# A change to a kernel

A Trainium2 kernel in raw Bass. Each change is traced through the code before it is run; then its result is given, and at the end why.

## The kernel

This version passes the check below. Parts that the changes do not touch are left out, as marked.

~~~python
from contextlib import ExitStack
import numpy as np
import concourse.bass as bass
from concourse import mybir
from concourse.alu_op_type import AluOpType as ALU
F32 = mybir.dt.float32
F32R = mybir.dt.float32r
BF16 = mybir.dt.bfloat16
I32 = mybir.dt.int32
U32 = mybir.dt.uint32
ACT = mybir.ActivationFunctionType
AX = mybir.AxisListType
B, LQ, C = 32, 112, 256
LKV, CTX = 375, 192
H, DK = 16, 64
HD = H * DK
P = 128
NP = B // 2
KT, KR = 3, LKV // 3
LKE = LKV + 1
NJ = HD // P
HB = H // 2
HP = H // 2
HALF = HP // 2
NS = 4
CT = CTX - P
EPS = 1e-5
SCALE = DK ** -0.5
E, FF = 8, 512
TOK = B * LQ
CAP = TOK // P * P
assert CAP == TOK
STRIDE = CAP + P
NT = (2 * TOK + E * (P - 1)) // P
assert NT % 4 == 3
IDLE = NT - 2 * TOK // P
FJ = FF // P
W = C + 2
def ahead(odd, s):
    first = [("K", 2 * s), ("V", ((0, 2), (1, 0), (1, 2))[s]) if s < 3 else ("K", 7)]
    if odd:
        second = [("K", 2 * s + 1), ("q", s)] if s < 3 else [("q", s)]
    else:
        second = [("K", 2 * s + 1), ("q", HALF + s)] if s < 3 else [("xT", 0)]
    third = {0: [], 1: [("V", (1, 1))], 2: [("V", (0, 0))], 3: [("V", (0, 1))]}[s]
    if not odd:
        third = {2: [("q", 7)], 3: [("xT", 1)]}.get(s, []) + third
    return [(odd, s, part, kind, a) for part, items in enumerate((first, second, third)) for kind, a in items]
PAIR = [it for odd in (0, 1) for s in range(NS) for it in ahead(odd, s)]
assert len(PAIR) % 2 == 0 and [it[3] for it in PAIR[-2:]] == ["q", "V"]
START = [(1, -1, 0, kind, a) for kind, a in (
    ("xT", 0), ("xT", 1), ("K", 0), ("K", 1), ("K", 2), ("K", 3), ("q", 0), ("q", 1), ("V", (0, 0)),
    ("K", 4), ("K", 5), ("q", 2), ("K", 6), ("K", 7), ("q", 3), ("V", (0, 1)))]
assert len(START) % 2 == 0
LAST = [it for it in PAIR if it[3] != "xT" and not (it[0] and (it[3] in "Kq" or it[4] in ((0, 0), (0, 1))))]
def n_split(items):
    return sum(it[3] != "V" for it in items)
class Ahead:
    def __init__(self, i):
        self.items = START if i is None else LAST if isinstance(i, int) and i == NP - 1 else PAIR
        k = 0 if i is None else i
        base = 0 if i is None else 1
        self.first = i is None
# ... lines 64 to 66 left out
        self.bank0 = base * len(START) % 2
    def at(self, odd, step):
        return [[k for k, it in enumerate(self.items) if it[:3] == (odd, step, part)] for part in range(3)]
    def find(self, odd, kind, a):
        return [k for k, it in enumerate(self.items) if (it[0], it[3], it[4]) == (odd, kind, a)][0]
    def bank(self, k):
        return (self.bank0 + k) % 2
    def made(self, k):
        return self.n0 + k + 1
    def split(self, k):
        return self.split0 + n_split(self.items[:k + 1])
    def values(self, k):
        return self.v0 + k + 1 - n_split(self.items[:k + 1])
    def split_in_pair_before(self, odd, kind, a):
        k = [n for n, it in enumerate(PAIR) if (it[0], it[3], it[4]) == (odd, kind, a)][0]
        return self.split0 - n_split(PAIR[k + 1:])
def known(v):
    return isinstance(v, int)
def there(v, end):
    return not known(v) or 0 <= v < end
def over_pairs(eng, body, first=1, end=NP - 1, tail=True):
    for i in range(first):
        body(i)
# ... lines 90 to 93 left out
    if tail:
        body(NP)
def over_tiles(eng, body):
    body(0)
    with eng.Fori(1, NT // 4) as i:
        body(i)
    body(NT // 4)
def dram_at(t, b):
    return t[b] if known(b) else t[bass.ds(b, 1)].rearrange("o q c -> (o q) c")
def attention_and_experts(nc, x, ctx_in, Wq, Wkv, Wproj, bproj, gate_w, gate_up_w, down_w, out):
    tokens = out[0:TOK, :].rearrange("(b q) c -> b q c", q=LQ)
    bins = nc.dram_tensor("bins", [E * STRIDE + IDLE * P, W], F32).ap()
    with ExitStack() as stack:
        base = (nc.sbuf_base + 63) // 64 * 64
        size = (nc.sbuf_usable_end - base) // 64 * 64 - 64
        stack.enter_context(nc.sbuf_tensor("arena", [P, size // 4], F32))
        place = {"at": base + 64}
        def sb(name, shape, dt):
            bytes_ = int(np.prod(shape[1:])) * (2 if dt == BF16 else 4)
            t = nc.alloc_sbuf_tensor_at(name, shape, dt, offset=place["at"])
            place["at"] += (bytes_ + 31) // 32 * 32
            assert place["at"] <= base + size, name
            return t
        def sem(name):
            return stack.enter_context(nc.semaphore(name))
        ident = sb("ident", [P, P], F32)
        before = sb("before", [LQ, LQ], BF16)
        ones = sb("ones", [LQ, P], BF16)
        iota_e = sb("iota_e", [P, E], F32)
        le_mask = sb("le_mask", [P, E, E], F32)
# ... lines 124 to 126 left out
        tile_row = sb("tile_row", [P, NT], I32)
        tile_expert = sb("tile_expert", [P, NT + 5], I32)
        dest = sb("dest", [LQ, 2], F32)
        dest_now = sb("dest_now", [P, 4], I32)
        share_now = sb("share_now", [P, 4], F32)
        wgu_at = place["at"]
        raw = sb("raw", [P, 2, 2 * 2 * FF], F32)
        shared_from = place["at"]
        WqH = sb("WqH", [P, 2, HD], F32R)
        WqL = sb("WqL", [P, 2, HD], F32R)
        WkH, WkL, WkT, WkU = (sb(f"Wk{n}", [P, HD], F32R) for n in "HLTU")
        WvH, WvL, WvT, WvU = (sb(f"Wv{n}", [P, HD], F32R) for n in "HLTU")
        K_h = sb("K_h", [P, NJ, LKE], F32R)
        K_l = sb("K_l", [P, NJ, LKE], F32R)
        q_h = sb("q_h", [P, NJ, 2 * LQ], F32R)
        q_l = sb("q_l", [P, NJ, 2 * LQ], F32R)
        V = sb("V", [KR, KT, HD], F32)
        prob = sb("prob", [LQ, 4, LKV], F32)
        probT = sb("probT", [KR, 4, KT * LQ], F32)
        x_sb = sb("x_sb", [LQ, 2, C], F32)
        expert_bytes = 2 * 2 * 2 * FF * 4
        assert place["at"] <= shared_from + (E - 1) * expert_bytes
        place["at"] = shared_from + (E - 1) * expert_bytes
        WpH = sb("WpH", [P, NJ, C], F32R)
        WpL = sb("WpL", [P, NJ, C], F32R)
        gw = sb("gw", [P, 2, E], F32)
        bias = sb("bias", [LQ, C], F32)
        neg_max = sb("neg_max", [LQ, 4], F32)
        row_sum = sb("row_sum", [LQ, 2, HB], F32)
        inv_sum = sb("inv_sum", [LQ, HB], F32)
        inv_wide = sb("inv_wide", [LQ, HB * DK], F32)
# ... lines 158 to 191 left out
        y_sb = sb("y_sb", [P, 2, 2, LKV], F32)
# ... lines 193 to 218 left out
        t_tc = sb("t_tc", [P, NT, E], F32)
        e_of = sb("e_of", [P, NT], F32)
        prev = sb("prev", [P, NT], F32)
        within = sb("within", [P, NT], F32)
        banks = [stack.enter_context(nc.psum_tensor(f"bank{k}", [P, 512], F32)) for k in range(8)]
        S_ps, A_ps, O_ps, C_ps = banks[0:4], banks[4:6], banks[6], banks[7]
        gate_ps, up_ps, hT_ps, hidT_ps = banks[0:2], banks[2:4], banks[4], banks[5]
        down_ps = banks[6:8]
        raw_in = [sem(f"raw_in{k}") for k in range(2)]
        small_in = sem("small_in")
        consts = sem("consts")
        passed = sem("passed")
        w_hi, w_lo = sem("w_hi"), sem("w_lo")
        wp_done = sem("wp_done")
        y_in = [sem(f"y_in{k}") for k in range(2)]
# ... lines 234 to 236 left out
        made = sem("made")
        hi_done, lo_done = sem("hi_done"), sem("lo_done")
        v_done = sem("v_done")
# ... lines 240 to 271 left out
        y_store = [sem("y_store0"), sem("y_store1")]
        N_CONSTS = 18
        N_PLAN = 13
        block = stack.enter_context(nc.Block())
        def load_expert(eng, e):
            eng.dma_start(Wgu[:, e, 1].bitcast(F32), gate_up_w[e].rearrange("(k p) n -> p k n", p=P)).then_inc(wgu_raw[e], 16)
        @block.sync
        def _(sp):
            assert shared_from == wgu_at + 4 * 2 * 2 * 2 * FF
            def load_y(b, slot):
                cols = ctx_in[b:b + 1] if known(b) else ctx_in[bass.ds(b, 1)]
                cols = cols.rearrange("o c n -> (o c) n")
                sp.dma_start(y_sb[:, slot, 0, :], cols[0:P]).then_inc(y_in[slot], 16)
                sp.dma_start(y_sb[0:CT, slot, 1, :], cols[P:CTX]).then_inc(y_in[slot], 16)
                sp.dma_start(y_sb[CT:P, slot, 1, :], cols[P:CTX]).then_inc(y_in[slot], 16)
            def load_x(pair):
                rows = x[bass.ds(2 * pair, 2)] if not known(pair) else x[2 * pair:2 * pair + 2]
                sp.dma_start(x_sb[:], rows.rearrange("b q c -> q b c")).then_inc(x_in, 16)
            blocks = bins[0:E * STRIDE, :].rearrange("(e n p) w -> n p e w", e=E, p=P)
            def prefill(k, slot):
                rows = blocks[k:k + 1] if known(k) else blocks[bass.ds(k, 1)]
                sp.dma_start(rows.rearrange("o p e w -> (o p) e w"),
                             pad_rows[:].unsqueeze(1).to_broadcast([P, E, W])).then_inc(prefilled[slot], 16)
            sp.sem_inc(x2_out[1], 16)
            load_y(0, 0)
            sp.dma_start(raw[:, 0, :], Wkv[0:P, :]).then_inc(raw_in[0], 16)
            load_x(0)
            sp.dma_start(raw[0:CT, 1, :], Wkv[P:CTX, :]).then_inc(raw_in[1], 16)
            sp.dma_start(raw[CT:P, 1, :], Wkv[P:CTX, :]).then_inc(raw_in[1], 16)
            load_y(1, 1)
            sp.dma_start(gw[:], gate_w.rearrange("(k p) e -> p k e", p=P)).then_inc(small_in, 16)
            sp.dma_start(bias[:], bproj.rearrange("(o c) -> o c", o=1).to_broadcast([LQ, C])).then_inc(small_in, 16)
            sp.wait_ge(w_lo, 3)
            sp.dma_start(raw[:, 0, :], Wq.rearrange("(k p) n -> p k n", p=P)).then_inc(raw_in[0], 16)
            sp.wait_ge(w_lo, 4)
            sp.dma_start(raw[:, 1, :], Wproj.rearrange("(k p) n -> p k n", p=P)).then_inc(raw_in[1], 16)
            sp.wait_ge(y_lo, 1)
            sp.wait_ge(yB_lo, 1)
            load_y(2, 0)
            sp.wait_ge(xn_done, 2)
            load_x(1)
            sp.wait_ge(y_lo, 2)
# ... lines 314 to 317 left out
                         pad_rows[:].unsqueeze(1).to_broadcast([P, IDLE, W])).then_inc(idle_out, 16)
            for k in range(2):
                prefill(k, k)
            def pair(i):
                a = Ahead(i)
                if known(i) and i == NP - 2:
                    sp.wait_ge(w_lo, 5)
                    sp.wait_ge(wp_done, 2)
                    load_expert(sp, 0)
                    sp.dma_start(Wd[:, 0:early].rearrange("p e k n -> p (e k) n"),
                                 down_w[0:early].rearrange("e (k p) n -> p (e k) n", p=P)).then_inc(wd_early, 16)
                for odd in (0, 1):
                    b = 2 * i + odd
                    if there(b, B):
                        if not known(b) or b >= 2:
                            sp.wait_ge(xb_done, b - 1)
                        sp.dma_start(x_res[:, odd, :], dram_at(x, b)).then_inc(xres_in[odd], 16)
                    if known(i) and i == NP - 1 and odd:
                        sp.wait_ge(made, a.made(a.find(0, "q", 7)))
                        load_expert(sp, 1)
                        sp.wait_ge(made, a.made(a.find(0, "K", HP - 1)))
                        load_expert(sp, 2)
                    if there(b - 1, B):
                        sp.wait_ge(x2_done, b)
                        sp.dma_start(dram_at(tokens, b - 1), x2[:, 1 - odd, :]).then_inc(x2_out[1 - odd], 16)
                    if not known(i) or i + 2 < NP:
                        sp.wait_ge(y_lo, b + 3)
                        sp.wait_ge(yB_lo, b + 3)
                        load_y(b + 4, odd)
                    if odd and (not known(i) or i + 2 < NP):
                        sp.wait_ge(xn_done, 2 * (i + 2))
                        load_x(i + 2)
                    if known(i) and i == NP - 1 and odd:
                        sp.wait_ge(made, a.n0 + len(a.items))
                        load_expert(sp, 3)
                        sp.dma_start(Wd[:, early:E].rearrange("p e k n -> p (e k) n"),
                                     down_w[early:E].rearrange("e (k p) n -> p (e k) n", p=P)).then_inc(wd_in, 16)
                    if there(b + 2, STRIDE // P):
                        sp.wait_ge(prefilled[odd], 16 * (i + 1))
                        prefill(b + 2, odd)
# ... lines 358 to 366 left out
            def load_rows(t, slot):
                r = sp.value_load(tile_row[0:1, t:t + 1] if known(t) else tile_row[0:1, bass.ds(t, 1)],
                                  min_val=0, max_val=E * STRIDE + (IDLE - 1) * P)
                sp.dma_start(h_in[:, slot, :], bins[bass.ds(r, P), :]).then_inc(h_in_ld[slot], 16)
# ... lines 371 to 384 left out
        def _(pool):
# ... lines 386 to 412 left out
            def norm_x(pair):
                pool.wait_ge(ag1, 2 * pair + 2)
                pool.sem_inc(passed, 1)
                pool.tensor_scalar(std1[:, :, 0], mv1[:, :, 1], EPS, None, ALU.add).then_inc(eps1, 1)
                pool.wait_ge(eps1, pair + 1)
                pool.tensor_tensor(std1[:, :, 1], std1[:, :, 0], minus_half[:, 0:2], ALU.pow).then_inc(rs1, 1)
                if not known(pair) or pair > 0:
                    a = Ahead(pair - 2 if not known(pair) or pair > 1 else None)
                    pool.wait_ge(made, a.made(a.find(int(a.first), "xT", 1)))
                pool.wait_ge(rs1, pair + 1)
                pool.sem_inc(passed, 1)
                for r in range(2):
                    pool.tensor_scalar(xn[:, r, :], x_sb[:, r, :], mv1[:, r, 0:1], std1[:, r, 1:2],
                                       ALU.subtract, ALU.mult).then_inc(xn_done, 1)
            norm_x(0)
            wp_hi, wp_lo = (t[:].rearrange("p k n -> p (k n)") for t in (WpH, WpL))
            pool.wait_ge(raw_in[1], 48)
            pool.tensor_copy(wp_hi, raw[:, 1, :]).then_inc(wp_done, 1)
            pool.wait_ge(wp_done, 1)
            pool.tensor_tensor(wp_lo, raw[:, 1, :], wp_hi.bitcast(F32), ALU.subtract).then_inc(wp_done, 1)
            def scatter(b, slot, blocks_before):
                pool.wait_ge(row_done, b + 1)
                pool.wait_ge(hn_twin, b + 1)
                pool.wait_ge(kept, 2 * b + 2)
                even, odd = ((b + 2) // 2, (b + 1) // 2) if known(b) else blocks_before
                pool.wait_ge(prefilled[0], 16 * (min(even, 15) if known(b) else even))
                if not known(b) or b >= 1:
                    pool.wait_ge(prefilled[1], 16 * (min(odd, 14) if known(b) else odd))
                pool.sem_inc(passed, 1)
                for k in range(2):
                    pool.indirect_dma_start(bins, bass.IndirectOffsetOnAxis(ap=bin_row[:, slot, k:k + 1], axis=0),
                                            hn[:, slot, k, :], None).then_inc(scattered[slot], 16)
            def lo_of_expert(e):
                pool.tensor_tensor(Wgu[:, e, 1], Wgu[:, e, 1].bitcast(F32), Wgu[:, e, 0].bitcast(F32),
                                   ALU.subtract).then_inc(wgu_ready, 1)
            def split_expert(e):
                pool.wait_ge(wgu_raw[e], 16)
# ... lines 450 to 452 left out
            def split_O(n, half, b):
# ... lines 454 to 458 left out
                lo = OT_l[:, HALF * half:HALF * half + HALF, :].rearrange("p j q -> p (j q)")
                pool.tensor_copy(hi, O_now[:]).then_inc(OT_hi, 1)
                pool.wait_ge(OT_hi, n + 1)
                pool.tensor_tensor(lo, O_now[:], hi.bitcast(F32), ALU.subtract).then_inc(OT_lo, 1)
            def split_y(b, slot, free):
                pool.wait_ge(y_in[slot], 48 * (b // 2 + 1) if known(b) else 48 * free[0])
                if known(b) and b == 1:
                    pool.wait_ge(y_lo, 1)
# ... lines 467 to 475 left out
            def pair(i):
                a = Ahead(i) if there(i, NP) else None
                for odd in (0, 1):
                    b = 2 * i + odd
                    if there(b - 1, B):
                        split_O(2 * b - 1, 1, b - 1)
                    if there(b, B):
                        pool.wait_ge(xres_in[odd], 16 * (i + 1))
                        if known(b) and b == 0:
                            pool.wait_ge(small_in, 32)
                        if not known(b) or b >= 2:
                            pool.wait_ge(x2_done, b - 1)
                        pool.tensor_tensor(x_bias[:, odd, :], x_res[:, odd, :], bias[:], ALU.add).then_inc(xb_done, 1)
                    if known(i) and i == NP - 1 and odd:
                        split_expert(1)
                    if there(b - 1, B):
                        pool.wait_ge(ag2, b)
                        pool.sem_inc(passed, 1)
                        pool.tensor_scalar(std2[:, 0:1], mv2[:, 1:2], EPS, None, ALU.add).then_inc(eps2, 1)
                        pool.wait_ge(eps2, b)
                        pool.tensor_tensor(std2[:, 1:2], std2[:, 0:1], minus_half[:, 0:1], ALU.pow).then_inc(rs2, 1)
                        if not known(b) or b >= 3:
                            pool.wait_ge(scattered[1 - odd], 32 * (i - 1 + odd))
                        pool.wait_ge(rs2, b)
                        pool.sem_inc(passed, 1)
                        for k, signal in enumerate((hn_done, hn_twin)):
                            pool.tensor_scalar(hn[:, 1 - odd, k, 0:C], x2[:, 1 - odd, :], mv2[:, 0:1], std2[:, 1:2],
                                               ALU.subtract, ALU.mult).then_inc(signal, 1)
                    if there(b - 2, B):
                        scatter(b - 2, odd, (i, i - 1 + odd))
                    if known(i) and i == NP - 1 and odd:
                        split_expert(2)
                    if there(b, B):
                        split_O(2 * b, 0, b)
                    if there(b, B) and (not known(i) or i + 1 < NP):
                        split_y(b + 2, odd, (i + 2, a.made(a.find(odd, "V", (1, 2)))))
                    if not odd and (not known(i) or i + 1 < NP):
                        norm_x(i + 1)
                    if known(i) and i == NP - 1 and not odd:
                        split_expert(0)
# ... lines 516 to 518 left out
            def four_tiles(i):
                for k in range(4):
                    t = 4 * i + k
                    if there(t - 1, NT):
# ... lines 523 to 527 left out
                        pool.indirect_dma_start(
                            out, bass.IndirectOffsetOnAxis(ap=dest_now[:, (k + 3) % 4:(k + 3) % 4 + 1], axis=0),
                            y_out[:, (k + 1) % 2, :], None, compute_op=ALU.add).then_inc(y_store[(k + 1) % 2], 16)
            over_tiles(pool, four_tiles)
        @block.scalar
        def _(act):
            def hi_of_weight(dst, slot, cols, loads, scale=1.0):
                act.wait_ge(raw_in[slot], 16 * loads)
                nc.scalar.mul(dst, raw[:, slot, cols], scale).then_inc(w_hi, 1)
            def evacuate(a, k):
                odd, step, part, kind, arg = a.items[k]
                src = A_ps[a.bank(k)]
                act.wait_ge(made, a.made(k))
                if kind == "V":
                    half, t = arg
                    nc.scalar.copy(V[:, t, half * 512:half * 512 + 512], src[0:KR, :]).then_inc(v_done, 1)
                elif kind == "K":
                    nc.scalar.copy(K_h[:, arg, :], src[:, 0:LKE]).then_inc(hi_done, 1)
                elif kind == "q":
                    nc.scalar.copy(q_h[:, arg, :], src[:, 0:2 * LQ]).then_inc(hi_done, 1)
                else:
                    nc.scalar.copy(xT_h[:, :, arg * LQ:arg * LQ + LQ],
                                   src[:, 0:2 * LQ].rearrange("p (k q) -> p k q", k=2)).then_inc(hi_done, 1)
            def hi_of_experts(first, end):
                for e in range(first, end):
                    act.wait_ge(wgu_raw[e], 16)
                    nc.scalar.copy(Wgu[:, e, 0], Wgu[:, e, 1].bitcast(F32)).then_inc(wgu_hi, 1)
            a = Ahead(None)
            act.wait_ge(y_in[0], 48)
            nc.scalar.copy(yA_h[:, 0, 0:LKV], y_sb[:, 0, 0, :]).then_inc(y_hi, 1)
            nc.scalar.copy(yB[:, 0, 0:LKV], y_sb[:, 0, 1, :]).then_inc(y_hi, 1)
            k_cols, v_cols = slice(0, HD), slice(HD, 2 * HD)
            hi_of_weight(WkH[:], 0, k_cols, 1)
            hi_of_weight(WkT[:], 1, k_cols, 2)
            hi_of_weight(WvH[:], 0, v_cols, 1)
            hi_of_weight(WvT[:], 1, v_cols, 2)
            evacuate(a, 0)
            evacuate(a, 1)
            hi_of_weight(WqH[:].rearrange("p k n -> p (k n)"), 0, slice(0, 2 * HD), 2, SCALE)
            for k in range(2, len(a.items)):
                evacuate(a, k)
            def weights_of(b, s, j):
                head = 4 * s + j
                act.wait_ge(max_done, H * b + head + 1)
                nc.scalar.activation(prob[:, j, :], S_ps[j][0:LQ, 0:LKV], ACT.Exp, bias=neg_max[:, j:j + 1],
                                     accum_out=row_sum[:, head // HB, head % HB:head % HB + 1]).then_inc(exp_done, 1)
            def turned(b, s, j):
                act.wait_ge(probT_made, H * b + 4 * s + j + 1)
                nc.scalar.copy(probT[:, j, :], S_ps[j][0:KR, 0:KT * LQ]).then_inc(probT_second, 1)
            def copy_inverses(n):
                act.wait_ge(inv_turned, n + 1)
                if not known(n) or n >= 1:
                    act.wait_ge(O_done, n)
                nc.scalar.copy(inv_rows[:], C_ps[:, 0:HALF * LQ]).then_inc(inv_out, 1)
            def pair(i):
                a = Ahead(i) if there(i, NP) else None
                for odd in (0, 1):
                    b = 2 * i + odd
                    for s in range(NS):
                        first, second, third = a.at(odd, s) if a else ([], [], [])
                        if there(b, B):
                            weights_of(b, s, 0)
                            weights_of(b, s, 1)
                        for k in first[:1]:
                            evacuate(a, k)
                        if there(b, B):
                            weights_of(b, s, 2)
                        for k in first[1:]:
                            evacuate(a, k)
                        if there(b, B):
                            weights_of(b, s, 3)
                        if s == 3 and there(b - 1, B):
                            act.wait_ge(top_neg, b)
                            nc.scalar.activation(gates[:], C_ps[0:LQ, 0:E], ACT.Exp,
                                                 bias=neg_top[:, 0:1]).then_inc(gates_done, 1)
                        for k in second:
                            evacuate(a, k)
                        if there(b, B):
                            turned(b, s, 2)
                            turned(b, s, 3)
                        for k in third:
                            evacuate(a, k)
                        if s % 2 and there(b, B):
                            copy_inverses(2 * b + s // 2)
                        if known(i) and i == NP - 1 and odd and s == NS - 1:
                            act.wait_ge(scores_made, B * H)
                            for e in (4, 5):
                                load_expert(act, e)
                        if known(i) and i == NP and not odd and s == 0:
                            act.wait_ge(pv_made, B * NS)
                            for e in (6, 7):
                                load_expert(act, e)
                            hi_of_experts(3, 5)
# ... lines 621 to 628 left out
            def hi_of_rows(t, slot):
                act.wait_ge(hT_made, t + 1)
                nc.scalar.copy(hT_h[:, slot].rearrange("p k n -> p (k n)"), hT_ps[:, 0:2 * P]).then_inc(hT_hi, 1)
            hi_of_rows(0, 0)
            hi_of_experts(6, E)
            def four_tiles(i):
                for k in range(4):
                    t = 4 * i + k
                    if there(t, NT):
                        act.wait_ge(gate_made, t + 1)
                        if not known(t) or t >= 1:
                            act.wait_ge(hid_done, t)
                        nc.scalar.activation(silu[:], gate_ps[k % 2][:], ACT.Silu).then_inc(silu_done, 1)
                    if there(t + 1, NT):
                        hi_of_rows(t + 1, (k + 1) % 2)
                    if there(t - 1, NT):
                        act.wait_ge(down_made, t)
                        if not known(t) or t >= 3:
                            act.wait_ge(y_store[(k + 1) % 2], 16 * (2 * i + (k - 1) // 2))
                        act.wait_ge(dest_done, t)
                        nc.scalar.mul(y_out[:, (k + 1) % 2, :], down_ps[(k + 1) % 2][:, 0:C],
                                      share_now[:, (k + 3) % 4:(k + 3) % 4 + 1]).then_inc(y_done, 1)
            over_tiles(act, four_tiles)
        @block.vector
        def _(dve):
            def norm_x(pair):
                dve.wait_ge(x_in, 16 * (pair + 1))
                if not known(pair) or pair > 0:
                    dve.wait_ge(xn_done, 2 * pair)
                for r in range(2):
                    nc.vector.bn_stats(stat1[:, r, :], x_sb[:, r, :]).then_inc(st1, 1)
                for r in range(2):
                    dve.wait_ge(st1, 2 * pair + 1 + r)
                    dve.sem_inc(passed, 1)
                    nc.vector.bn_aggr(mv1[:, r, :], stat1[:, r, :]).then_inc(ag1, 1)
            def low_part(a, k):
                odd, step, part, kind, arg = a.items[k]
                if kind == "V":
                    return
                src = A_ps[a.bank(k)]
                dve.wait_ge(hi_done, a.split(k))
                if kind == "K":
                    lo, ps, hi = K_l[:, arg, :], src[:, 0:LKE], K_h[:, arg, :]
                elif kind == "q":
                    lo, ps, hi = q_l[:, arg, :], src[:, 0:2 * LQ], q_h[:, arg, :]
                else:
                    lo, hi = xT_l[:, :, arg * LQ:arg * LQ + LQ], xT_h[:, :, arg * LQ:arg * LQ + LQ]
                    ps = src[:, 0:2 * LQ].rearrange("p (k q) -> p k q", k=2)
                nc.vector.tensor_tensor(lo, ps, hi.bitcast(F32), ALU.subtract).then_inc(lo_done, 1)
            def split_context(b, slot):
                dve.wait_ge(y_hi, 2 * b + 2)
                nc.vector.tensor_tensor(yB[CT:P, slot, 0:LKV], y_sb[CT:P, slot, 1, :], yB[CT:P, slot, 0:LKV].bitcast(F32),
                                        ALU.subtract).then_inc(yB_lo, 1)
            a = Ahead(None)
            dve.wait_ge(y_hi, 1)
            nc.vector.tensor_tensor(yA_l[:, 0, 0:LKV], y_sb[:, 0, 0, :], yA_h[:, 0, 0:LKV].bitcast(F32),
                                    ALU.subtract).then_inc(y_lo, 1)
            split_context(0, 0)
            norm_x(0)
            dve.wait_ge(w_hi, 1)
            nc.vector.tensor_tensor(WkL[:], raw[:, 0, 0:HD], WkH[:].bitcast(F32), ALU.subtract).then_inc(w_lo, 1)
            dve.wait_ge(w_hi, 2)
            nc.vector.tensor_tensor(WkU[:], raw[:, 1, 0:HD], WkT[:].bitcast(F32), ALU.subtract).then_inc(w_lo, 1)
            dve.wait_ge(w_hi, 3)
            nc.vector.tensor_tensor(WvL[:], raw[:, 0, HD:2 * HD], WvH[:].bitcast(F32), ALU.subtract).then_inc(w_lo, 1)
            dve.wait_ge(w_hi, 4)
            nc.vector.tensor_tensor(WvU[:], raw[:, 1, HD:2 * HD], WvT[:].bitcast(F32), ALU.subtract).then_inc(w_lo, 1)
            low_part(a, 0)
            low_part(a, 1)
            dve.wait_ge(w_hi, 5)
            nc.vector.scalar_tensor_tensor(WqL[:].rearrange("p k n -> p (k n)"), raw[:, 0, :], SCALE,
                                           WqH[:].rearrange("p k n -> p (k n)").bitcast(F32),
                                           ALU.mult, ALU.subtract).then_inc(w_lo, 1)
            for k in range(2, len(a.items)):
                low_part(a, k)
            split_context(1, 1)
            def invert_sums(n, half):
                dve.wait_ge(exp_done, HB * n + HB)
                if not known(n) or n >= 1:
                    dve.wait_ge(inv_turned, n)
                nc.vector.reciprocal(inv_sum[:], row_sum[:, half, :]).then_inc(inv_small, 1)
                dve.wait_ge(inv_small, n + 1)
                nc.vector.tensor_copy(inv_wide[:].rearrange("p (h d) -> p h d", h=HB),
                                      inv_sum[:].unsqueeze(2).to_broadcast([LQ, HB, DK])).then_inc(inv_done, 1)
# ... lines 713 to 773 left out
            def most(b, s, j):
                dve.wait_ge(scores_made, H * b + 4 * s + j + 1)
                nc.vector.tensor_reduce(neg_max[:, j:j + 1], S_ps[j][0:LQ, 0:LKV],
                                        AX.X, ALU.max, negate=True).then_inc(max_done, 1)
            def turned(b, s, j):
                dve.wait_ge(probT_made, H * b + 4 * s + j + 1)
                nc.vector.tensor_copy(probT[:, j, :], S_ps[j][0:KR, 0:KT * LQ]).then_inc(probT_first, 1)
# ... lines 781 to 879 left out
        def _(pe):
            mm = nc.tensor.matmul
            def split_product(dst, pairs):
                todo = [(w, m) for wh, wl, mh, ml in pairs for w, m in ((wh, mh), (wh, ml), (wl, mh))]
                for n, (w, m) in enumerate(todo):
                    last = mm(dst, w, m, start=n == 0, stop=n == len(todo) - 1)
                return last
            def make(a, k, pair):
                odd, step, part, kind, arg = a.items[k]
                dst = A_ps[a.bank(k)]
                if not a.first or k >= 2:
                    if k >= 2:
                        if a.items[k - 2][3] == "V":
                            pe.wait_ge(v_done, a.values(k - 2))
                        else:
                            pe.wait_ge(lo_done, a.split(k - 2))
                    elif k == 1:
                        pe.wait_ge(v_done, a.v0)
                    else:
                        pe.wait_ge(lo_done, a.split0)
                slot = 1 - odd
                if kind == "xT":
                    pe.wait_ge(xn_done, 2 * (0 if a.first else pair + 1) + arg + 1)
                    for t in range(2):
                        last = nc.tensor.transpose(dst[:, t * LQ:t * LQ + LQ], xn[:, arg, t * P:t * P + P],
                                                   ident[0:LQ, 0:LQ])
                elif kind == "K":
                    if arg == 0:
                        pe.wait_ge(y_lo, 1 if a.first else 2 * pair + odd + 2)
                        pe.wait_ge(yB_lo, 1 if a.first else 2 * pair + odd + 2)
                    c = slice(arg * P, arg * P + P)
                    last = product_ctx(dst[:, 0:LKE], (WkH, WkL, WkT, WkU), c, slot, slice(0, LKE), True)
                elif kind == "q":
                    if arg == 0:
                        pe.wait_ge(lo_done, a.split(a.find(1 if a.first else 0, "xT", 1)))
                        if a.first:
                            pe.wait_ge(w_lo, 5)
                    c = slice(arg * P, arg * P + P)
                    last = split_product(dst[:, 0:2 * LQ], [(WqH[:, t, c], WqL[:, t, c], xT_h[:, t, :], xT_l[:, t, :])
                                                            for t in range(2)])
                else:
                    half, t = arg
                    if arg not in ((0, 0), (0, 1)):
                        slot = odd
                    if a.first:
                        pe.wait_ge(w_lo, 4)
                    c = slice(half * 512, half * 512 + 512)
                    last = product_ctx(dst[0:KR, :], (WvH, WvL, WvT, WvU), c, slot, slice(t * KR, t * KR + KR), False)
                last.then_inc(made, 1)
            def product_ctx(dst, weights, c, slot, rows, weights_stay):
                high, low, tail, tail_low = (w[:, c] for w in weights)
                todo = [(high, yA_h[:, slot, rows]), (high, yA_l[:, slot, rows]), (low, yA_h[:, slot, rows]),
                        (tail, yB[:, slot, rows]), (tail_low, yB[:, slot, rows])]
                for n, (w, y) in enumerate(todo):
                    last = mm(dst, w if weights_stay else y, y if weights_stay else w,
                              start=n == 0, stop=n == len(todo) - 1)
                return last
            pe.wait_ge(consts, N_CONSTS)
            a = Ahead(None)
            for k in range(len(a.items)):
                if k == 2:
                    pe.wait_ge(w_lo, 2)
                make(a, k, None)
            def scores(a, odd, s):
                if odd:
                    pe.wait_ge(lo_done, a.split(a.find(0, "K", 2 * s + 1)))
                elif s < 2:
                    pe.wait_ge(lo_done, a.split_in_pair_before(1, "q", 2 * s + 1))
                else:
                    pe.wait_ge(lo_done, a.split(a.find(0, "q", 2 * s + 1)))
                q = slice(odd * LQ, odd * LQ + LQ)
                todo = [(q_h, K_h), (q_h, K_l), (q_l, K_h)]
                for k in range(2):
                    p = 2 * s + k
                    for n, (w, m) in enumerate(todo):
                        for r in range(2):
                            rows = slice(r * DK, r * DK + DK)
                            last = mm(S_ps[2 * k + r][0:LQ, 0:LKE], w[rows, p, q], m[rows, p, :],
                                      start=n == 0, stop=n == len(todo) - 1)
                            if n == len(todo) - 1:
                                last.then_inc(scores_made, 1)
# ... lines 961 to 967 left out
            def weigh(a, odd, s, b):
                if s == 0:
                    if not known(b) or b >= 1:
                        pe.wait_ge(O_done, 2 * b)
                    pe.wait_ge(v_done, a.values(a.find(odd, "V", (0, KT - 1))))
                if s == 2:
                    pe.wait_ge(O_done, 2 * b + 1)
                    pe.wait_ge(v_done, a.values(a.find(odd, "V", (1, KT - 1))))
                for k in range(2):
                    p = 2 * s + k
# ... lines 978 to 991 left out
            def project(b):
# ... lines 993 to 996 left out
                split_product(C_ps[0:LQ, 0:C], [(OT_h[:, j, :], OT_l[:, j, :], WpH[:, j, :], WpL[:, j, :])
                                                for j in range(NJ)]).then_inc(proj_made, 1)
            def count(b):
                pe.wait_ge(chosen_done, b + 1)
# ... lines 1001 to 1023 left out
            def pair(i):
                a = Ahead(i) if there(i, NP) else None
                for odd in (0, 1):
                    b = 2 * i + odd
                    for s in range(NS):
                        first, second, third = a.at(odd, s) if a else ([], [], [])
                        if there(b, B):
                            scores(a, odd, s)
                        for k in first[:1]:
                            make(a, k, i)
                        if s == 1 and there(b - 2, B):
                            count(b - 2)
                        if s == 3 and there(b - 1, B):
                            gate_logits(b - 1)
# ... lines 1038 to 1124 left out
_INS = ["x", "ctx_768", "L0_xattn_Wq", "L0_xattn_Wkv", "L0_xattn_Wproj", "L0_xattn_bproj",
        "L0_ffn_gate_w", "L0_ffn_gate_up_w", "L0_ffn_down_w"]
def kernel(**inputs):
# ... lines 1128 to 1131 left out
    for name in _INS:
        a = np.ascontiguousarray(inputs[name] if name != "ctx_768" else np.swapaxes(inputs[name], 1, 2))
        arrays[f"in_{name}"] = a
        args.append(nc.dram_tensor(f"in_{name}", a.shape, mybir.dt.from_np(a.dtype), kind="ExternalInput").ap())
    out = nc.dram_tensor("out", (TOK + P, C), F32, kind="ExternalOutput").ap()
# ... lines 1137 to 1140 left out
~~~

## The check

Each version is built for the chip and then run in the instruction-level simulator with its race detector on. The run must end, and the outputs must be finite and agree with the reference within bounds. A version can fail by a data race, a semaphore race, a deadlock, NaN or inf, wrong values, a read of memory that it has not written, or a refusal by the build. The simulator fills memory that was never written with NaN and refuses most reads of bytes that still belong to an earlier tile.

## Change 1, to the kernel above

~~~diff
--- before.py
+++ after.py
@@ -49,8 +49,9 @@
 PAIR = [it for odd in (0, 1) for s in range(NS) for it in ahead(odd, s)]
 assert len(PAIR) % 2 == 0 and [it[3] for it in PAIR[-2:]] == ["q", "V"]
 START = [(1, -1, 0, kind, a) for kind, a in (
-    ("xT", 0), ("xT", 1), ("K", 0), ("K", 1), ("K", 2), ("K", 3), ("q", 0), ("q", 1), ("V", (0, 0)),
-    ("K", 4), ("K", 5), ("q", 2), ("K", 6), ("K", 7), ("q", 3), ("V", (0, 1)))]
+    ("K", 0), ("xT", 0), ("xT", 1), ("K", 1), ("K", 2), ("K", 3), ("q", 0), ("q", 1),
+    ("K", 4), ("K", 5), ("q", 2), ("K", 6), ("K", 7), ("V", (0, 0)), ("q", 3), ("V", (0, 1)))]
+START_BANKS = [k % 6 for k in range(len(START) - 2)] + [0, 1]
 assert len(START) % 2 == 0
 LAST = [it for it in PAIR if it[3] != "xT" and not (it[0] and (it[3] in "Kq" or it[4] in ((0, 0), (0, 1))))]
 def n_split(items):
@@ -70,7 +71,9 @@
     def find(self, odd, kind, a):
         return [k for k, it in enumerate(self.items) if (it[0], it[3], it[4]) == (odd, kind, a)][0]
     def bank(self, k):
-        return (self.bank0 + k) % 2
+        return START_BANKS[k] if self.first else (self.bank0 + k) % 2
+    def bank_before(self, k):
+        return max([n for n in range(k) if self.bank(n) == self.bank(k)], default=None)
     def made(self, k):
         return self.n0 + k + 1
     def split(self, k):
@@ -114,6 +117,9 @@
             place["at"] += (bytes_ + 31) // 32 * 32
             assert place["at"] <= base + size, name
             return t
+        def split_in_place(name, shape):
+            whole = nc.alloc_sbuf_tensor_at(name + "_whole", shape, F32, offset=place["at"])
+            return sb(name, shape, F32R), whole
         def sem(name):
             return stack.enter_context(nc.semaphore(name))
         ident = sb("ident", [P, P], F32)
@@ -130,12 +136,13 @@
         dest_now = sb("dest_now", [P, 4], I32)
         share_now = sb("share_now", [P, 4], F32)
         wgu_at = place["at"]
-        raw = sb("raw", [P, 2, 2 * 2 * FF], F32)
+        place["at"] += 2 * 2 * 2 * FF * 4
         shared_from = place["at"]
         WqH = sb("WqH", [P, 2, HD], F32R)
-        WqL = sb("WqL", [P, 2, HD], F32R)
-        WkH, WkL, WkT, WkU = (sb(f"Wk{n}", [P, HD], F32R) for n in "HLTU")
-        WvH, WvL, WvT, WvU = (sb(f"Wv{n}", [P, HD], F32R) for n in "HLTU")
+        WqL, wq = split_in_place("WqL", [P, 2, HD])
+        WkH, WvH, WkT, WvT = (sb(f"W{n}", [P, HD], F32R) for n in ("kH", "vH", "kT", "vT"))
+        (WkL, wk), (WvL, wv), (WkU, wk_tail), (WvU, wv_tail) = (
+            split_in_place(f"W{n}", [P, HD]) for n in ("kL", "vL", "kU", "vU"))
         K_h = sb("K_h", [P, NJ, LKE], F32R)
         K_l = sb("K_l", [P, NJ, LKE], F32R)
         q_h = sb("q_h", [P, NJ, 2 * LQ], F32R)
@@ -148,7 +155,7 @@
         assert place["at"] <= shared_from + (E - 1) * expert_bytes
         place["at"] = shared_from + (E - 1) * expert_bytes
         WpH = sb("WpH", [P, NJ, C], F32R)
-        WpL = sb("WpL", [P, NJ, C], F32R)
+        WpL, wp = split_in_place("WpL", [P, NJ, C])
         gw = sb("gw", [P, 2, E], F32)
         bias = sb("bias", [LQ, C], F32)
         neg_max = sb("neg_max", [LQ, 4], F32)
@@ -222,9 +229,10 @@
         within = sb("within", [P, NT], F32)
         banks = [stack.enter_context(nc.psum_tensor(f"bank{k}", [P, 512], F32)) for k in range(8)]
         S_ps, A_ps, O_ps, C_ps = banks[0:4], banks[4:6], banks[6], banks[7]
+        START_ps = A_ps + S_ps
         gate_ps, up_ps, hT_ps, hidT_ps = banks[0:2], banks[2:4], banks[4], banks[5]
         down_ps = banks[6:8]
-        raw_in = [sem(f"raw_in{k}") for k in range(2)]
+        wk_in, wk_tail_in, wv_in, wv_tail_in, wq_in, wp_in = (sem(f"{n}_in") for n in ("wk", "wk_tail", "wv", "wv_tail", "wq", "wp"))
         small_in = sem("small_in")
         consts = sem("consts")
         passed = sem("passed")
@@ -275,15 +283,24 @@
         block = stack.enter_context(nc.Block())
         def load_expert(eng, e):
             eng.dma_start(Wgu[:, e, 1].bitcast(F32), gate_up_w[e].rearrange("(k p) n -> p k n", p=P)).then_inc(wgu_raw[e], 16)
+        def context(b):
+            cols = ctx_in[b:b + 1] if known(b) else ctx_in[bass.ds(b, 1)]
+            return cols.rearrange("o c n -> (o c) n")
+        def load_context(eng, b, slot):
+            eng.dma_start(y_sb[:, slot, 0, :], context(b)[0:P]).then_inc(y_in[slot], 16)
+        def load_context_tail(eng, b, slot):
+            eng.dma_start(y_sb[0:CT, slot, 1, :], context(b)[P:CTX]).then_inc(y_in[slot], 16)
+            eng.dma_start(y_sb[CT:P, slot, 1, :], context(b)[P:CTX]).then_inc(y_in[slot], 16)
+        def load_tail(eng, w, cols, landed):
+            eng.dma_start(w[0:CT, :], Wkv[P:CTX, cols]).then_inc(landed, 16)
+            eng.dma_start(w[CT:P, :], Wkv[P:CTX, cols]).then_inc(landed, 16)
+        k_cols, v_cols = slice(0, HD), slice(HD, 2 * HD)
         @block.sync
         def _(sp):
             assert shared_from == wgu_at + 4 * 2 * 2 * 2 * FF
             def load_y(b, slot):
-                cols = ctx_in[b:b + 1] if known(b) else ctx_in[bass.ds(b, 1)]
-                cols = cols.rearrange("o c n -> (o c) n")
-                sp.dma_start(y_sb[:, slot, 0, :], cols[0:P]).then_inc(y_in[slot], 16)
-                sp.dma_start(y_sb[0:CT, slot, 1, :], cols[P:CTX]).then_inc(y_in[slot], 16)
-                sp.dma_start(y_sb[CT:P, slot, 1, :], cols[P:CTX]).then_inc(y_in[slot], 16)
+                load_context(sp, b, slot)
+                load_context_tail(sp, b, slot)
             def load_x(pair):
                 rows = x[bass.ds(2 * pair, 2)] if not known(pair) else x[2 * pair:2 * pair + 2]
                 sp.dma_start(x_sb[:], rows.rearrange("b q c -> q b c")).then_inc(x_in, 16)
@@ -293,18 +310,15 @@
                 sp.dma_start(rows.rearrange("o p e w -> (o p) e w"),
                              pad_rows[:].unsqueeze(1).to_broadcast([P, E, W])).then_inc(prefilled[slot], 16)
             sp.sem_inc(x2_out[1], 16)
-            load_y(0, 0)
-            sp.dma_start(raw[:, 0, :], Wkv[0:P, :]).then_inc(raw_in[0], 16)
+            load_context(sp, 0, 0)
+            sp.dma_start(wk[:], Wkv[0:P, k_cols]).then_inc(wk_in, 16)
             load_x(0)
-            sp.dma_start(raw[0:CT, 1, :], Wkv[P:CTX, :]).then_inc(raw_in[1], 16)
-            sp.dma_start(raw[CT:P, 1, :], Wkv[P:CTX, :]).then_inc(raw_in[1], 16)
+            sp.dma_start(wq[:], Wq.rearrange("(k p) n -> p k n", p=P)).then_inc(wq_in, 16)
+            sp.dma_start(wv[:], Wkv[0:P, v_cols]).then_inc(wv_in, 16)
             load_y(1, 1)
+            sp.dma_start(wp[:], Wproj.rearrange("(k p) n -> p k n", p=P)).then_inc(wp_in, 16)
             sp.dma_start(gw[:], gate_w.rearrange("(k p) e -> p k e", p=P)).then_inc(small_in, 16)
             sp.dma_start(bias[:], bproj.rearrange("(o c) -> o c", o=1).to_broadcast([LQ, C])).then_inc(small_in, 16)
-            sp.wait_ge(w_lo, 3)
-            sp.dma_start(raw[:, 0, :], Wq.rearrange("(k p) n -> p k n", p=P)).then_inc(raw_in[0], 16)
-            sp.wait_ge(w_lo, 4)
-            sp.dma_start(raw[:, 1, :], Wproj.rearrange("(k p) n -> p k n", p=P)).then_inc(raw_in[1], 16)
             sp.wait_ge(y_lo, 1)
             sp.wait_ge(yB_lo, 1)
             load_y(2, 0)
@@ -321,8 +335,6 @@
             def pair(i):
                 a = Ahead(i)
                 if known(i) and i == NP - 2:
-                    sp.wait_ge(w_lo, 5)
-                    sp.wait_ge(wp_done, 2)
                     load_expert(sp, 0)
                     sp.dma_start(Wd[:, 0:early].rearrange("p e k n -> p (e k) n"),
                                  down_w[0:early].rearrange("e (k p) n -> p (e k) n", p=P)).then_inc(wd_early, 16)
@@ -426,10 +438,10 @@
                                        ALU.subtract, ALU.mult).then_inc(xn_done, 1)
             norm_x(0)
             wp_hi, wp_lo = (t[:].rearrange("p k n -> p (k n)") for t in (WpH, WpL))
-            pool.wait_ge(raw_in[1], 48)
-            pool.tensor_copy(wp_hi, raw[:, 1, :]).then_inc(wp_done, 1)
+            pool.wait_ge(wp_in, 16)
+            pool.tensor_copy(wp_hi, wp[:].rearrange("p k n -> p (k n)")).then_inc(wp_done, 1)
             pool.wait_ge(wp_done, 1)
-            pool.tensor_tensor(wp_lo, raw[:, 1, :], wp_hi.bitcast(F32), ALU.subtract).then_inc(wp_done, 1)
+            pool.tensor_tensor(wp_lo, wp[:].rearrange("p k n -> p (k n)"), wp_hi.bitcast(F32), ALU.subtract).then_inc(wp_done, 1)
             def scatter(b, slot, blocks_before):
                 pool.wait_ge(row_done, b + 1)
                 pool.wait_ge(hn_twin, b + 1)
@@ -531,12 +543,11 @@
             over_tiles(pool, four_tiles)
         @block.scalar
         def _(act):
-            def hi_of_weight(dst, slot, cols, loads, scale=1.0):
-                act.wait_ge(raw_in[slot], 16 * loads)
-                nc.scalar.mul(dst, raw[:, slot, cols], scale).then_inc(w_hi, 1)
+            def hi_of_weight(hi, whole, scale=1.0):
+                nc.scalar.mul(hi, whole, scale).then_inc(w_hi, 1)
             def evacuate(a, k):
                 odd, step, part, kind, arg = a.items[k]
-                src = A_ps[a.bank(k)]
+                src = START_ps[a.bank(k)]
                 act.wait_ge(made, a.made(k))
                 if kind == "V":
                     half, t = arg
@@ -553,18 +564,25 @@
                     act.wait_ge(wgu_raw[e], 16)
                     nc.scalar.copy(Wgu[:, e, 0], Wgu[:, e, 1].bitcast(F32)).then_inc(wgu_hi, 1)
             a = Ahead(None)
+            load_context_tail(act, 0, 0)
+            load_tail(act, wk_tail, k_cols, wk_tail_in)
+            load_tail(act, wv_tail, v_cols, wv_tail_in)
             act.wait_ge(y_in[0], 48)
             nc.scalar.copy(yA_h[:, 0, 0:LKV], y_sb[:, 0, 0, :]).then_inc(y_hi, 1)
             nc.scalar.copy(yB[:, 0, 0:LKV], y_sb[:, 0, 1, :]).then_inc(y_hi, 1)
-            k_cols, v_cols = slice(0, HD), slice(HD, 2 * HD)
-            hi_of_weight(WkH[:], 0, k_cols, 1)
-            hi_of_weight(WkT[:], 1, k_cols, 2)
-            hi_of_weight(WvH[:], 0, v_cols, 1)
-            hi_of_weight(WvT[:], 1, v_cols, 2)
-            evacuate(a, 0)
-            evacuate(a, 1)
-            hi_of_weight(WqH[:].rearrange("p k n -> p (k n)"), 0, slice(0, 2 * HD), 2, SCALE)
-            for k in range(2, len(a.items)):
+            act.wait_ge(wk_in, 16)
+            hi_of_weight(WkH[:], wk[:])
+            act.wait_ge(wk_tail_in, 32)
+            hi_of_weight(WkT[:], wk_tail[:])
+            act.wait_ge(wq_in, 16)
+            hi_of_weight(WqH[:].rearrange("p k n -> p (k n)"), wq[:].rearrange("p k n -> p (k n)"), SCALE)
+            for k in range(a.find(1, "K", 4)):
+                evacuate(a, k)
+            act.wait_ge(wv_in, 16)
+            hi_of_weight(WvH[:], wv[:])
+            act.wait_ge(wv_tail_in, 32)
+            hi_of_weight(WvT[:], wv_tail[:])
+            for k in range(a.find(1, "K", 4), len(a.items)):
                 evacuate(a, k)
             def weights_of(b, s, j):
                 head = 4 * s + j
@@ -665,7 +683,7 @@
                 odd, step, part, kind, arg = a.items[k]
                 if kind == "V":
                     return
-                src = A_ps[a.bank(k)]
+                src = START_ps[a.bank(k)]
                 dve.wait_ge(hi_done, a.split(k))
                 if kind == "K":
                     lo, ps, hi = K_l[:, arg, :], src[:, 0:LKE], K_h[:, arg, :]
@@ -685,21 +703,22 @@
                                     ALU.subtract).then_inc(y_lo, 1)
             split_context(0, 0)
             norm_x(0)
-            dve.wait_ge(w_hi, 1)
-            nc.vector.tensor_tensor(WkL[:], raw[:, 0, 0:HD], WkH[:].bitcast(F32), ALU.subtract).then_inc(w_lo, 1)
-            dve.wait_ge(w_hi, 2)
-            nc.vector.tensor_tensor(WkU[:], raw[:, 1, 0:HD], WkT[:].bitcast(F32), ALU.subtract).then_inc(w_lo, 1)
+            def low_of_weight(n, lo, whole, hi):
+                dve.wait_ge(w_hi, n)
+                nc.vector.tensor_tensor(lo, whole, hi.bitcast(F32), ALU.subtract).then_inc(w_lo, 1)
+            low_of_weight(1, WkL[:], wk[:], WkH[:])
+            low_of_weight(2, WkU[:], wk_tail[:], WkT[:])
+            for k in range(a.find(1, "K", 1)):
+                low_part(a, k)
+            wq_hi, wq_lo, wq_all = (t[:].rearrange("p k n -> p (k n)") for t in (WqH, WqL, wq))
             dve.wait_ge(w_hi, 3)
-            nc.vector.tensor_tensor(WvL[:], raw[:, 0, HD:2 * HD], WvH[:].bitcast(F32), ALU.subtract).then_inc(w_lo, 1)
-            dve.wait_ge(w_hi, 4)
-            nc.vector.tensor_tensor(WvU[:], raw[:, 1, HD:2 * HD], WvT[:].bitcast(F32), ALU.subtract).then_inc(w_lo, 1)
-            low_part(a, 0)
-            low_part(a, 1)
-            dve.wait_ge(w_hi, 5)
-            nc.vector.scalar_tensor_tensor(WqL[:].rearrange("p k n -> p (k n)"), raw[:, 0, :], SCALE,
-                                           WqH[:].rearrange("p k n -> p (k n)").bitcast(F32),
+            nc.vector.scalar_tensor_tensor(wq_lo, wq_all, SCALE, wq_hi.bitcast(F32),
                                            ALU.mult, ALU.subtract).then_inc(w_lo, 1)
-            for k in range(2, len(a.items)):
+            for k in range(a.find(1, "K", 1), a.find(1, "K", 4)):
+                low_part(a, k)
+            low_of_weight(4, WvL[:], wv[:], WvH[:])
+            low_of_weight(5, WvU[:], wv_tail[:], WvT[:])
+            for k in range(a.find(1, "K", 4), len(a.items)):
                 low_part(a, k)
             split_context(1, 1)
             def invert_sums(n, half):
@@ -886,13 +905,14 @@
                 return last
             def make(a, k, pair):
                 odd, step, part, kind, arg = a.items[k]
-                dst = A_ps[a.bank(k)]
-                if not a.first or k >= 2:
-                    if k >= 2:
-                        if a.items[k - 2][3] == "V":
-                            pe.wait_ge(v_done, a.values(k - 2))
+                dst = START_ps[a.bank(k)]
+                same = a.bank_before(k)
+                if not a.first or same is not None:
+                    if same is not None:
+                        if a.items[same][3] == "V":
+                            pe.wait_ge(v_done, a.values(same))
                         else:
-                            pe.wait_ge(lo_done, a.split(k - 2))
+                            pe.wait_ge(lo_done, a.split(same))
                     elif k == 1:
                         pe.wait_ge(v_done, a.v0)
                     else:
@@ -913,7 +933,7 @@
                     if arg == 0:
                         pe.wait_ge(lo_done, a.split(a.find(1 if a.first else 0, "xT", 1)))
                         if a.first:
-                            pe.wait_ge(w_lo, 5)
+                            pe.wait_ge(w_lo, 3)
                     c = slice(arg * P, arg * P + P)
                     last = split_product(dst[:, 0:2 * LQ], [(WqH[:, t, c], WqL[:, t, c], xT_h[:, t, :], xT_l[:, t, :])
                                                             for t in range(2)])
@@ -922,7 +942,7 @@
                     if arg not in ((0, 0), (0, 1)):
                         slot = odd
                     if a.first:
-                        pe.wait_ge(w_lo, 4)
+                        pe.wait_ge(w_lo, 5)
                     c = slice(half * 512, half * 512 + 512)
                     last = product_ctx(dst[0:KR, :], (WvH, WvL, WvT, WvU), c, slot, slice(t * KR, t * KR + KR), False)
                 last.then_inc(made, 1)
@@ -937,16 +957,19 @@
             pe.wait_ge(consts, N_CONSTS)
             a = Ahead(None)
             for k in range(len(a.items)):
-                if k == 2:
+                if k == 0:
                     pe.wait_ge(w_lo, 2)
                 make(a, k, None)
-            def scores(a, odd, s):
+            def scores(a, odd, s, b):
                 if odd:
                     pe.wait_ge(lo_done, a.split(a.find(0, "K", 2 * s + 1)))
                 elif s < 2:
                     pe.wait_ge(lo_done, a.split_in_pair_before(1, "q", 2 * s + 1))
                 else:
                     pe.wait_ge(lo_done, a.split(a.find(0, "q", 2 * s + 1)))
+                if known(b) and b == 0 and s == 0:
+                    start = Ahead(None)
+                    pe.wait_ge(lo_done, start.split(start.find(1, "K", 6)))
                 q = slice(odd * LQ, odd * LQ + LQ)
                 todo = [(q_h, K_h), (q_h, K_l), (q_l, K_h)]
                 for k in range(2):
@@ -1028,7 +1051,7 @@
                     for s in range(NS):
                         first, second, third = a.at(odd, s) if a else ([], [], [])
                         if there(b, B):
-                            scores(a, odd, s)
+                            scores(a, odd, s, b)
                         for k in first[:1]:
                             make(a, k, i)
                         if s == 1 and there(b - 2, B):
~~~

### Trace

1. Hunks in order.
- START is reordered and START_BANKS added; `bank` and `bank_before` change.
- `split_in_place` gives an F32 and an F32R name to the same bytes.
- `raw` becomes a bare gap; Wk/Wv are laid out as kH, vH, kT, vT, kL, vL, kU, vU; WpL is split in place.
- START_ps adds S_ps; six load semaphores replace raw_in.
- Load helpers are added, the sp loads are regrouped, and tail loads move to the act queue.
- sp drops `w_lo` 5 and `wp_done` 2 before expert 0.
- Pool waits wp_in; act and dve use the new names and a new order.
- `make` waits by bank, w_lo constants change, and `scores` gains `b` and one wait.

2. START by hand: 0 K0, 1 xT0, 2 xT1, 3 K1, 4 K2, 5 K3, 6 q0, 7 q1, 8 K4, 9 K5, 10 q2, 11 K6, 12 K7, 13 V00, 14 q3, 15 V01. Bank indices are 0..5, 0..5, 0, 1, 0, 1. START_ps maps 0 and 1 to banks 4 and 5, and 2..5 to banks 0..3. Does each reuse wait for its reader? k=6 waits lo_done 1, k=7 waits 2, k=8..11 wait 3..6, k=12 waits 7, k=13 waits 8, k=14 waits 13 (K7), and k=15 waits v_done 1. The low part itself waits on hi_done, so both readers are past. Each reuse is covered.

3. Handover to pair 0: bank0 is 16 % 2 = 0. k=0 waits lo_done split0 = 14, covering q3 in bank index 0. k=1 waits v_done v0, covering V01 in index 1. For k>=2 `bank_before` yields k-2, as before. LAST has consecutive parity too.

4. Does `scores(0,0,0)` overwrite S_ps too early? Last users are k=8, 9, 10, 11. The new wait is `start.split(start.find(1, "K", 6))` = 12, and the dve low parts run in order. The older wait gives 14 - 6 = 8, which is xT0, xT1, K0..K3, q0, q1: exactly items 0..7. The next step's wait is 14. Both numbers agree with the new order.

5. Weight order. w_hi is 1 WkH, 2 WkT, 3 WqH, 4 WvH, 5 WvT. w_lo is 1 WkL, 2 WkU, 3 WqL, 4 WvL, 5 WvU. PE waits w_lo 2 at k=0, 3 at q0, 5 at V. These match the writers.

6. Could the start deadlock? act raises w_hi 3, then evacuates 0..7. dve does w_lo 1 and 2, low parts 0..2, w_lo 3, low parts 3..7, w_lo 4 and 5, then 8 onward. PE at k=6 needs lo_done 3 and w_lo 3; k=7 needs lo_done 2. act reaches w_hi 4 after made 8, which PE reaches without w_lo 4. V00 at k=13 needs w_lo 5, behind nothing PE has yet to issue. No cycle appears.

7. In-place splits. DMA writes wk and act reads it behind wk_in 16. dve waits w_hi 1, then reads wk and writes WkL on identical addresses. The tails wait for 32, both DMAs. wq and wv follow the same pattern. Pool waits wp_in 16, copies the high part, waits wp_done 1, then subtracts in place. The context waits y_in[0] 48, the full count of three DMAs from two queues, so no partial total can satisfy it. The next load into that slot waits y_lo 1 and yB_lo 1.

8. The removed waits before `load_expert(sp, 0)` guarded raw. The gap is 2*2*2*512*4 = 16384 bytes, and `shared_from == wgu_at + 4 * 2 * 2 * 2 * FF` still holds. No printed tensor occupies that gap now, so expert 0 overwrites nothing printed. The definitions of Wgu and Wd are left out. Yet that assertion, `expert_bytes`, and `place["at"] = shared_from + (E - 1) * expert_bytes` fix expert e at wgu_at + 16384*e.

9. What does the new Wk/Wv layout put under experts 1 to 3? Relative to shared_from, WqH and WqL take 0..16383, which is expert 1. Each Wk/Wv piece is 1024*4 = 4096 bytes. Formerly expert 2 (16384..32767) held WkH, WkL, WkT, WkU, and expert 3 held the four Wv pieces. Now expert 2 holds WkH, WvH, WkT, WvT, and expert 3 holds WkL, WvL, WkU, WvU.

10. When is expert 2 loaded? On sp, at i = 15 and odd: `sp.wait_ge(made, a.made(a.find(0, "K", HP - 1)))`, then `load_expert(sp, 2)`. That wait means the last K product, K7 in even step 3, is done. It sufficed while expert 2 covered only Wk pieces. `load_expert` writes `Wgu[:, e, 1]`, 2*2*FF*4 = 8192 bytes, the second half of the expert by its index: WkT and WvT in the new layout.

11. Does PE still read WvT after K7? LAST drops odd K, odd q, odd V(0,0) and odd V(0,1), but keeps odd V(0,2), V(1,0), V(1,1), V(1,2); even V(0,1) also follows K7. Each calls `product_ctx(dst[0:KR, :], (WvH, WvL, WvT, WvU), ...)`, whose fourth product reads `tail` = WvT. None is counted by the made value sp waits for. The wait on all items, `a.n0 + len(a.items)`, stands only before expert 3.

12. Could another wait on sp order it? Before the load in the odd half sp has waited xb_done b - 1 = 30 and the two made values; neither implies the odd V items. x2_done comes after the load. PE waits on nothing tied to wgu_raw[2] before those V products. So the DMA write of WvT and PE's reads are unordered in both directions. Pool's `split_expert(2)` body is partly unseen; the conclusion does not need it, although the first half of the expert now covers WvH as well.

13. Remaining places. Expert 3 is loaded after every made item, so its new mix of low pieces is dead. Expert 1 still matches Wq and waits for q7. Experts 4 to 7 lie over K_h and later tensors, whose offsets are unchanged because the total of the weights is the same.

14. Weighing: the start phase, its PSUM reuse and its semaphores close. The late load of expert 2 over WvT has no ordering against five V products in the last pair. That is unordered on every schedule, and wrong V values would only follow from it. The forecast is that the race detector reports this SBUF conflict first.

Verdict before the run: it fails with a data race (chance of passing: 4 in 100).

### Result

The version failed with a data race.

~~~text
RaceCondition: Single-core race (core 0)
READ(WvT_68) without proper synchronization with prior op WRITE(Wgu_131) that updates wgu_raw2 to 16, but this READ only waited on wgu_raw2 >= 0. The prior op is SDMA packets on HWDGE queue of SP (qSPDynamicHW) engines 0,1,2,3,4,5,6,7,8,9,10,11,12,13,14,15 (#211 on engine 0).
Prior Instruction I-335 :  SP DMACopy wait:S[made]>=603 out=[dt.float32@Wgu_131_set+10240:[[32768, 128], [1024, 2], [1, 1024]]] in=[dt.float32@in_L0_ffn_gate_up_w_set+524288:[[1024, 128], [131072, 2], [1, 1024]]] queue=qSPDynamicHW mode=Copy oob_is_err=True cce_op=AluOpType.bypass single_packet=False ant_dge_precooked=True  update:S[wgu_raw2]+=16
Current Instruction I-5280 :  PE Matmult out=[dt.float32@bank5_set:[[512, 125], [1, 512]]] in=[dt.float32r@WvT_68_set:[[1024, 128], [1, 512]], dt.float32r@yB_127_set+501:[[752, 128], [1, 125]]] start_tensor_calc=False stop_tensor_calc=False tile_size=(128, 128) tile_position=(0, 0) 
~~~

## Trying a fix

Steps 9 to 11 found this: Wgu_131+10240 is expert 2's second half; made 603 is K7; yB_127+501 marks even V(0,1), made 604, reading WvT_68. Expert 2 must cover Wk only: regrouping allocations restores that without delaying the load, also moving WvH away.

~~~diff
--- before.py
+++ after.py
@@ -141,7 +141,8 @@
         WqH = sb("WqH", [P, 2, HD], F32R)
         WqL, wq = split_in_place("WqL", [P, 2, HD])
-        WkH, WvH, WkT, WvT = (sb(f"W{n}", [P, HD], F32R) for n in ("kH", "vH", "kT", "vT"))
-        (WkL, wk), (WvL, wv), (WkU, wk_tail), (WvU, wv_tail) = (
-            split_in_place(f"W{n}", [P, HD]) for n in ("kL", "vL", "kU", "vU"))
+        WkH, WkT = (sb(f"Wk{n}", [P, HD], F32R) for n in "HT")
+        (WkL, wk), (WkU, wk_tail) = (split_in_place(f"Wk{n}", [P, HD]) for n in "LU")
+        WvH, WvT = (sb(f"Wv{n}", [P, HD], F32R) for n in "HT")
+        (WvL, wv), (WvU, wv_tail) = (split_in_place(f"Wv{n}", [P, HD]) for n in "LU")
         K_h = sb("K_h", [P, NJ, LKE], F32R)
         K_l = sb("K_l", [P, NJ, LKE], F32R)
~~~

Four Wk pieces of 4096 bytes fill 16384..32767 past shared_from, all of expert 2; the Wv pieces fill expert 3, whose load waits for every made item. The total of eight pieces is unchanged, so later offsets and the space assertion hold. The loads and in-place splits keep their names and semaphores. The remaining risk is a later fault in the expert phase that this race hid, and that seems small. Chance of passing: 92 in 100.

The patched version passed the check.

The run confirms that the regrouped pieces pass the whole check; the patched version was not run on a chip. It cures the fault, adds no wait and leaves the early load and in-place splits intact, giving up only the new interleaving of Wk and Wv. "Expert 2 must cover Wk only" is too strong: waiting for the V products would serve too. `yB_127+501` alone also fits odd V(1,1); WvT's first 512 columns exclude it.

## Why change 1 failed

The rule comes from the message: an engine's read and a DMA's write of the same bytes must be ordered by synchronization. In the first kernel expert 2 held only Wk pieces, dead once K7 is made, and the Wv pieces lay in expert 3, behind `a.n0 + len(a.items)`.

A chip could be harmed too (not run): the code has no wait here, so expert weights can land in WvT before those products.

The trace in hindsight. The forecast was right. Steps 9 to 11 decided it, and they hold. The bank waits of step 2, the 8, 12 and 14 of step 4 and the weight counts of step 5 recount the same.

Steps 8 and 10 inferred the left-out Wgu shape; the message's partition step of 32768 elements (8*4096) agrees with it. Step 12's claim that PE waits on nothing tied to `wgu_raw[2]` went beyond the printed lines; `wgu_raw2 >= 0` settles it for the read named. The WvH overlap in step 12 rests on the partly unseen `split_expert`; the patched version puts WvH in expert 3, so it is gone there.

To carry over. When a change reorders tensors in an arena that a later load reuses, recompute which tensor lies under each load and check that the waits ahead of the load cover that tensor's last use, not just the use for which they were written.
